# A change to a kernel

A Trainium2 kernel in Tile for eight cores. Each change is traced through the code before it is run; then its result is given, and at the end why.

## The inputs

From the reference program:

~~~python
kernel_name = 'mk_adaln_d1_jaxref_r4_c7d84d'
~~~

The reference program's inputs, by name, type and shape, before any split over the cores:

~~~text
L0_attn_x: bfloat16 [2, 2048, 256]
L0_attn_Wqkv: bfloat16 [256, 256]
L0_attn_temp: bfloat16 [16, 1]
L0_attn_Wout: bfloat16 [256, 256]
L0_attn_bout: bfloat16 [256]
L0_ffn_g1: bfloat16 [256]
L0_ffn_g2: bfloat16 [256]
L0_ffn_Wq: bfloat16 [256, 256]
L0_ffn_Wkc: bfloat16 [64, 256]
L0_ffn_Wvc: bfloat16 [64, 256]
L0_ffn_Wo: bfloat16 [256, 256]
L0_ffn_Wr: bfloat16 [8, 256]
L0_ffn_expert_bias: bfloat16 [8]
L0_ffn_sW1: bfloat16 [256, 256]
L0_ffn_sW2: bfloat16 [256, 256]
L0_ffn_sW3: bfloat16 [256, 256]
L0_ffn_eW1: bfloat16 [8, 256, 256]
L0_ffn_eW2: bfloat16 [8, 256, 256]
L0_ffn_eW3: bfloat16 [8, 256, 256]
L0_c: bfloat16 [2, 256]
L0_wmod: bfloat16 [256, 1536]
~~~

## The kernel

This version passes the check below. Parts that the changes do not touch are left out, as marked.

~~~python
from concourse import mybir
import concourse.bass as bass
from concourse.masks import make_identity
BF, F32, FR, I32 = mybir.dt.bfloat16, mybir.dt.float32, mybir.dt.float32r, mybir.dt.int32
AF = mybir.ActivationFunctionType
ALU = mybir.AluOpType
AX = mybir.AxisListType
GROUPS = [list(range(8))]
def input_shard_spec():
    return {"L0_attn_x": (None, ("core_a", "core_b", "hbm"), None)}
def kernel(tc, ins, outs):
    nc = tc.nc
    out = outs[0]
    x = ins["L0_attn_x"]
    V, S, G, T, Y = nc.vector, nc.scalar, nc.gpsimd, nc.tensor, nc.sync
    def gather(pairs, pat="R p f -> S p R f"):
        with tc.collective(replica_groups=GROUPS, shared_outs=[d for d, _ in pairs], sems=len(pairs)) as cc:
            incs = [cc.remote_dma_broadcast_einops(d, s, remote_sem=sem, repeat=pat) for (d, s), sem in zip(pairs, cc.sems)]
            for (d, _), sem, inc in zip(pairs, cc.sems, incs):
                cc.wait_inc(sem, inc, acquire=[d])
    with tc.sbuf_pool(name="const", bufs=1) as C:
        NP = tc.sbuf_pool(name="natural", bufs=1)
        NW = NP.__enter__()
        WP = tc.sbuf_pool(name="work", bufs=1)
        W = WP.__enter__()
        EP = tc.sbuf_pool(name="early", bufs=1)
        EW = EP.__enter__()
        KEEP = {"ident", "idf", "idr", "ones", "ones_f", "colf", "ebB", "gbB", "woT", "wrT", "eps5", "eps6"}
        KEEP |= {n + b for n in ("XT", "KT", "VA", "QT", "KG", "VG", "x1", "shift") for b in ("0", "1", "00", "01", "10", "11")}
        KEEP |= {"WTall"}
        EARLY = {"rows", "xt", "wmod", "n_L0_attn_Wqkv", "n_L0_attn_Wout", "tempB", "warm_src", "hind", "xn", "wqkvT", "hT", "w2", "wsb", "w2t"}
        EARLY |= {"wog", "u", "woutT", "uT", "dg", "wos", "xn20", "XG0", "SQ0", "Rb0", "wts", "hindT", "hs", "Pi", "Pin", "Pib", "dsel", "gs1", "gs2"}
        def new(shape, name, dt=F32):
            return (C if name in KEEP else EW if name in EARLY else W).tile(shape, dt, name=name)
        PSP = tc.psum_pool(name="ps1", bufs=1)
        PS = PSP.__enter__()
        def bank(tag="bk"):
            return PS.tile([128, 512], F32, name="bk" + tag, tag=tag, bufs=4 if tag == "bk" else 2)
        def bbank():
            return PS.tile([128, 1024], BF, name="wt", tag="wt", bufs=2)
        MS = tc.manual_schedule()
# ... lines 42 to 47 left out
        def load_w(name):
            t = new([128, 2, 256], "n_" + name, BF)
            Y.dma_start(out=t[:], in_=ins[name].rearrange("(m p) d -> p m d", p=128))
            return t
# ... lines 52 to 67 left out
        wo_n = load_w("L0_ffn_Wo")
# ... lines 69 to 71 left out
        wn = NW.tile([128, 3, 9, 2, 256], BF, name="wn")
        for i, sh in enumerate(("sW1", "sW3", "sW2")):
            Y.dma_start(out=wn[:, i, 8], in_=ins["L0_ffn_" + sh].rearrange("(m p) d -> p m d", p=128))
        def load_experts(eng, e0, e1, gate=None):
            for i, nm in enumerate(("eW1", "eW3", "eW2")):
                if gate is not None:
                    eng.tensor_copy(wn[0:1, i, e0, 0, 0:1], gate)
                Y.dma_start(out=wn[:, i, e0:e1], in_=ins["L0_ffn_" + nm][e0:e1].rearrange("e (m p) d -> p e m d", p=128))
# ... lines 80 to 82 left out
        ident = new([128, 128], "ident", BF)
# ... lines 84 to 93 left out
        ones_f = new([128, 128], "ones_f")
        V.memset(ones_f[:], 1.0)
        ones = new([128, 128], "ones", FR)
# ... lines 97 to 99 left out
        idf = new([128, 128], "idf")
        V.tensor_copy(idf[:], ident[:])
        idr = new([128, 128], "idr", FR)
        V.tensor_copy(idr[:], ident[:])
        def warm(n, wb=None):
            if n:
                wb = bank() if wb is None else wb
                for _ in range(n):
                    T.matmul(wb[:], warm_src[:, 0:128], warm_src[:], start=True, stop=True)
        warm(8)
        ORDER = (8, 0, 1, 2, 3, 4, 5, 6, 7)
        WI = {"eW1": 0, "eW3": 1, "eW2": 2}
        EI = {e: i for i, e in enumerate(ORDER)}
        WTall = new([128, 27 * 512], "WTall", BF)
        WT = WTall[:].rearrange("p (i w k o) -> p i w k o", i=9, w=3, k=2)
        todo = [(nm, e) for e in ORDER for nm in ("eW1", "eW3", "eW2")]
        XG = [new([128, 2, 256], f"XG{b}", FR) for b in range(2)]
        SQ = [new([128, 2, 256], f"SQ{b}", FR) for b in range(2)]
        XT = [new([128, 2, 256], f"XT{b}", FR) for b in range(2)]
        KT = [new([128, 128], f"KT{b}", FR) for b in range(2)]
        VA = [new([128, 2, 65], f"VA{b}", FR) for b in range(2)]
        QT = [new([128, 4, 256], f"QT{b}", FR) for b in range(2)]
        KG = [new([128, 8, 128], f"KG{b}", FR) for b in range(2)]
        VG = [new([128, 8, 130], f"VG{b}", FR) for b in range(2)]
        x1 = [new([128, 512], f"x1{b}") for b in range(2)]
        shift = [[new([128, 1], f"shift{b}{hp}") for hp in range(2)] for b in range(2)]
        def fill_t(alloc):
            two = [todo.pop(0) for _ in range(min(2, len(todo)))]
            if not two:
                return lambda eng: None
            p = alloc()
            for i, (nm, e) in enumerate(two):
                for k in range(2):
                    for m in range(2):
                        c = i * 4 + k * 2 + m
                        T.transpose(p[:, c * 128 : (c + 1) * 128], wn[:, WI[nm], e, m, k * 128 : (k + 1) * 128], ident[:])
            e, i0 = two[0][1], WI[two[0][0]]
            c0 = (EI[e] * 3 + i0) * 512
            dst = WTall[:, c0 : c0 + 512 * len(two)]
            def evac(eng):
                (V.tensor_copy if eng is V else S.copy)(dst, p[:, 0 : 512 * len(two)])
            return evac
        def fill(n, eng, alloc):
            for _ in range(n):
                fill_t(alloc)(eng)
        mv = new([128, 4, 2], "mv")
        rs = new([128, 4], "rs")
        nmr = new([128, 4], "nmr")
        xn = new([128, 4, 256], "xn", FR)
        def stats(b):
            sts = []
            for j in range(2):
                sts.append(W.tile([128, 6], F32, name="st", bufs=4))
                V.bn_stats(sts[j][:], xt[:, 2 * b + j, :])
            return sts
        def rstd(b, sts):
            for j in range(2):
                V.bn_aggr(mv[:, 2 * b + j, :], sts[j][:])
            sl = slice(2 * b, 2 * b + 2)
            S.activation(rs[:, sl], mv[:, sl, 1], AF.Ln, bias=eps5[:], scale=1.0)
            S.activation(rs[:, sl], rs[:, sl], AF.Exp, scale=-0.5)
        def norm1(b):
            t = 2 * b
            V.scalar_tensor_tensor(out=nmr[:, t + 1 : t + 2], in0=mv[:, t + 1, 0:1], scalar=-1.0, in1=rs[:, t + 1 : t + 2], op0=ALU.mult, op1=ALU.mult)
            V.tensor_scalar(out=xn[:, t, :], in0=xt[:, t, :], scalar1=mv[:, t, 0:1], scalar2=rs[:, t : t + 1], op0=ALU.subtract, op1=ALU.mult)
            S.activation(xn[:, t + 1, :], xt[:, t + 1, :], AF.Identity, bias=nmr[:, t + 1 : t + 2], scale=rs[:, t + 1 : t + 2])
# ... lines 166 to 190 left out
        def modulation(mps, js):
            for jm in range(js[0] * 2, js[1] * 2):
                for k in range(2):
                    T.matmul(mps[:, jm * 6 : jm * 6 + 6], wmod[:, k, jm * 128 : (jm + 1) * 128], csp[:, k].rearrange("p b s -> p (b s)"), start=(k == 0), stop=(k == 1))
        def modsum(mps, js):
            V.reduce_sum(mod[:, js[0] : js[1]].rearrange("p j m b -> p (j m b)"), mps[:, js[0] * 12 : js[1] * 12].rearrange("p (a s) -> p a s", s=3), axis=AX.X)
        pts = {}
        def xn_t(b):
            pts[b] = pts.get(b) or [bank(), bank()]
            for j in range(2):
                t = b * 2 + j
                for k in range(2):
                    T.transpose(pts[b][k][:, j * 128 : (j + 1) * 128].bitcast(FR), xn[:, t, k * 128 : (k + 1) * 128], idr[:])
# ... lines 204 to 241 left out
        V.scalar_tensor_tensor(out=gab[:], in0=sgn[:], scalar=-1.0, in1=gab[:], op0=ALU.add, op1=ALU.mult)
        gbo = new([128, 2, 2], "gbo")
        V.tensor_tensor(out=gbo[:], in0=gab[:, 0], in1=colf[:, :, 2:3].broadcast_to((128, 2, 2)), op=ALU.mult)
        AG = new([128, 2, 2], "AG")
        SG = new([128, 2, 2], "SG")
        g1bc = colf[:, :, 3:4].broadcast_to((128, 2, 2))
        V.tensor_tensor(out=AG[:], in0=A2[:], in1=g1bc, op=ALU.mult)
        V.tensor_tensor(out=SG[:], in0=mod[:, 3], in1=g1bc, op=ALU.mult)
# ... lines 250 to 255 left out
        w2 = new([128, 2, 512], "w2", BF)
        ssq = new([128, 4], "ssq")
        wsb = new([128, 256], "wsb")
        V.tensor_copy(wsb[:], wps[1][:, 256:512])
        V.scalar_tensor_tensor(out=w2[:, 1, 256:512], in0=wsb[:], scalar=1.0, in1=wsb[:], op0=ALU.mult, op1=ALU.mult, accum_out=ssq[:, 3:4])
        for m, b in ((0, 0), (0, 1), (1, 0)):
            sl = slice(b * 256, (b + 1) * 256)
            S.activation(w2[:, m, sl], wps[m][:, sl], AF.Square, accum_out=ssq[:, m * 2 + b : m * 2 + b + 1])
        gs1 = new([128, 8, 4], "gs1")
        gather([(gs1[:], ssq[:])])
        wtk = [bank(), bank()]
        for b in range(2):
            for j in range(2):
                t = b * 2 + j
                for k in range(2):
                    T.matmul(wtk[b][:, j * 256 : (j + 1) * 256], hT[:, k, t * 128 : (t + 1) * 128], wqkvT[:, k, :], start=(k == 0), stop=(k == 1))
# ... lines 272 to 277 left out
        hind4 = hind[:].rearrange("p m b h -> p (m b) h")
        V.tensor_tensor(out=hindT[:], in0=hind4, in1=tempB[:].unsqueeze(1).broadcast_to((128, 4, 16)), op=ALU.mult)
        x1p = [bank("x1p"), bank("x1p")]
        for b in range(2):
            for j in range(2):
                T.matmul(x1p[b][:, j * 256 : (j + 1) * 256], ident[:], xt[:, b * 2 + j, :], start=(j == 0), stop=False)
        def x1_bias(b):
            for j in range(2):
                for k in range(2):
                    T.matmul(x1p[b][:, j * 256 + k * 128 : j * 256 + (k + 1) * 128], ones[:], dg[:, b, k, :], start=False, stop=False)
# ... lines 288 to 295 left out
        V.tensor_tensor(out=hs[:].rearrange("p m b h -> p (m b) h"), in0=hindT[:], in1=n2[:].unsqueeze(2).broadcast_to((128, 4, 16)), op=ALU.mult)
# ... lines 297 to 308 left out
        V.tensor_tensor(out=Pi[:], in0=lv, in1=lmx[:].unsqueeze(2).broadcast_to((128, 4, 16)), op=ALU.subtract)
        S.activation(Pi[:], Pi[:], AF.Exp)
        wqT = new([128, 2, 4, 2, 64], "wqT", FR)
        def prep_wq():
            p = bbank()
            for k in range(2):
                for m in range(2):
                    T.transpose(p[:, (k * 2 + m) * 128 : (k * 2 + m + 1) * 128], wq_n[:, m, k * 128 : (k + 1) * 128], ident[:])
            S.copy(wqT[:].rearrange("p k h a d -> p (k h) a d"), p[:, 0:512].rearrange("p (c d) -> p c d", d=64).unsqueeze(2).broadcast_to((128, 8, 2, 64)))
# ... lines 318 to 333 left out
        V.tensor_tensor(out=Pib[:], in0=Pi[:], in1=lb, op=ALU.mult)
        V.tensor_tensor(out=Pin[:], in0=Pi[:], in1=lb, op=ALU.mult)
# ... lines 336 to 338 left out
        for i in range(6):
            m, b = i // 2, i % 2
            for j in range(2):
                if i < 4:
                    T.matmul(dps[:, i * 16 : (i + 1) * 16], w2t[:, b, j * 256 + m * 128 : j * 256 + (m + 1) * 128], Pib[:, b * 2 + j, :], start=(j == 0), stop=False)
            for j in range(2):
                T.matmul(dps[:, i * 16 : (i + 1) * 16], onesb[:], Pib[:, b * 2 + j, :], start=(i >= 4 and j == 0), stop=(j == 1))
        u = new([128, 4, 256], "u", FR)
        def u_(b):
            eng, src = ((V, wtk[0]), (G, wts))[b]
            eng.tensor_tensor(out=u[:, 2 * b : 2 * b + 2, :].rearrange("p t (h d) -> p t h d", d=16), in0=src[:].rearrange("p (t h d) -> p t h d", t=2, d=16), in1=Pin[:, 2 * b : 2 * b + 2, :].unsqueeze(3).broadcast_to((128, 2, 16, 16)), op=ALU.mult)
        for k in range(2):
            V.tensor_scalar_mul(dg[:, 1, k, :], idf[:], gbo[:, k, 1:2])
        dsel = new([128, 2, 4, 16], "dsel")
        E8 = 1e-8 / 8
        V.scalar_tensor_tensor(out=dsel[:, 0], in0=dps[:, 0:64].rearrange("p (i h) -> p i h", i=4), scalar=E8, in1=hind4, op0=ALU.add, op1=ALU.mult)
        V.scalar_tensor_tensor(out=dsel[:, 1].rearrange("p (m b) h -> p m (b h)", m=2), in0=dps[:, 64:96].unsqueeze(1).broadcast_to((128, 2, 32)), scalar=E8, in1=hind[:].rearrange("p m b h -> p m (b h)"), op0=ALU.add, op1=ALU.mult)
        u_(1)
        st2 = new([128, 8], "st2")
        V.reduce_sum(st2[:], dsel[:].rearrange("p a i h -> p (a i) h"), axis=AX.X)
        gs2 = new([128, 8, 8], "gs2")
        gather([(gs2[:], st2[:])])
        u_(0)
        woutT = new([128, 2, 2, 256], "woutT")
        uT = new([128, 2, 512], "uT", FR)
        for b in range(2):
            p = bank("wt")
            for k in range(2):
                for m in range(2):
                    T.transpose(p[:, k * 256 + m * 128 : k * 256 + (m + 1) * 128].bitcast(FR), wog[:, b, m, k * 128 : (k + 1) * 128], idr[:])
            S.copy(woutT[:, b].rearrange("p k o -> p (k o)"), p[:])
        x1_bias(1)
        late = fill_t(bbank)
        up = [bank(), bank()]
        for t in range(4):
            for k in range(2):
                T.transpose(up[k][:, t * 128 : (t + 1) * 128].bitcast(FR), u[:, t, k * 128 : (k + 1) * 128], idr[:])
        for k in (1, 0):
            S.copy(uT[:, k, :], up[k][:])
        s2 = new([128, 2, 4], "s2")
        V.reduce_sum(s2[:].rearrange("p a i -> p (a i)"), gs2[:].rearrange("p r f -> p f r"), axis=AX.X)
        V.reciprocal(s2[:, 0], s2[:, 0])
        nat = new([128, 2, 2], "nat")
        V.scalar_tensor_tensor(out=nat[:].rearrange("p m b -> p (m b)"), in0=s2[:, 0], scalar=-1.0, in1=s2[:, 1], op0=ALU.mult, op1=ALU.mult)
# ... lines 383 to 393 left out
        def rsqrt_act(dst, src, eps, scale, pool):
            ln = pool.tile([128, 2], F32, name="ln", bufs=2)
            S.activation(ln[:], src, AF.Ln, bias=eps, scale=scale)
            S.activation(dst, ln[:], AF.Exp, scale=-0.5)
        def front_ln(b, v):
            m2 = new([128, 2, 2], f"mv2{b}")
            sts = []
            for j in range(2):
                sts.append(W.tile([128, 6], F32, name="st", bufs=4))
                V.bn_stats(sts[j][:], v[:, j * 256 : (j + 1) * 256])
            for j in range(2):
                V.bn_aggr(m2[:, j, :], sts[j][:])
            r2 = new([128, 2], f"rs2{b}")
            rsqrt_act(r2[:], m2[:, :, 1], eps5[:], 1.0, W)
            xn2 = new([128, 2, 256], f"xn2{b}")
            nm2 = new([128, 1], f"nm2{b}")
            if b == 0:
                V.scalar_tensor_tensor(out=nm2[:], in0=m2[:, 1, 0:1], scalar=-1.0, in1=r2[:, 1:2], op0=ALU.mult, op1=ALU.mult)
                S.activation(xn2[:, 1, :], v[:, 256:512], AF.Identity, bias=nm2[:], scale=r2[:, 1:2])
            for j in range(2 - (b == 0)):
                V.tensor_scalar(out=xn2[:, j, :], in0=v[:, j * 256 : (j + 1) * 256], scalar1=m2[:, j, 0:1], scalar2=r2[:, j : j + 1], op0=ALU.subtract, op1=ALU.mult)
            return xn2
        def front_x(b, xn2, alloc):
            pt = [alloc(), alloc()]
            for k in range(2):
                for j in range(2):
                    T.transpose(pt[k][:, j * 128 : (j + 1) * 128], xn2[:, j, k * 128 : (k + 1) * 128], idf[:])
            for k in range(2):
                V.tensor_scalar(out=XG[b][:, k, :], in0=pt[k][:, 0:256], scalar1=AG[:, k, b : b + 1], scalar2=SG[:, k, b : b + 1], op0=ALU.mult, op1=ALU.add)
                if b == 0:
                    S.activation(SQ[b][:, 1 - k, :], pt[1 - k][:, 0:256], AF.Square, bias=mod[:, 3, 1 - k, b : b + 1], scale=A2[:, 1 - k, b : b + 1])
            return pt
        def front_xt(b, pt):
            for k in range(2):
                V.tensor_scalar(out=XT[b][:, k, :], in0=pt[k][:, 0:256], scalar1=A2[:, k, b : b + 1], scalar2=mod[:, 3, k, b : b + 1], op0=ALU.mult, op1=ALU.add)
        def front_kv(b, alloc):
            rp = alloc()
            for k in range(2):
                T.matmul(rp[:, 0:256], ones[:], SQ[b][:, k, :], start=(k == 0), stop=(k == 1))
            Rb = new([128, 256], f"Rb{b}", FR)
            Rl = new([128, 256], f"Rl{b}")
            S.activation(Rl[:], rp[:, 0:256], AF.Ln, bias=eps6[:], scale=1.0 / 256)
            S.activation(Rb[:], Rl[:], AF.Exp, scale=-0.5)
            Rf = Rb[:].bitcast(F32)
            kp = alloc()
            for k in range(2):
                T.matmul(kp[:, 0:256], wkT[:, k, :], XG[b][:, k, :], start=(k == 0), stop=(k == 1))
            for j in range(2):
                pr = slice(j * 64, (j + 1) * 64)
                V.tensor_tensor(out=KT[b][pr, :], in0=kp[pr, j * 128 : (j + 1) * 128], in1=Rf[pr, j * 128 : (j + 1) * 128], op=ALU.mult)
            yield
            for hp in range(2):
                qp = alloc()
                for hh in range(2):
                    for k in range(2):
                        T.matmul(qp[:, hh * 256 : (hh + 1) * 256], wqT[:, k, hp * 2 + hh].rearrange("p a d -> p (a d)"), XG[b][:, k, :], start=(k == 0), stop=(k == 1))
                V.tensor_tensor(out=QT[b][:, hp * 2 : hp * 2 + 2, :], in0=qp[:].rearrange("p (h q) -> p h q", h=2), in1=Rf.unsqueeze(1).broadcast_to((128, 2, 256)), op=ALU.mult)
                yield
            V.tensor_copy(VA[b][:, :, 64:65], ones_f[:, 0:2].unsqueeze(2))
            vp = alloc()
            for j in range(2):
                T.matmul(vp[:, 128 + j * 2 : 130 + j * 2], Rb[0:1, j * 128 : (j + 1) * 128], ones[0:1, 0:2], start=True, stop=True)
            for j in range(2):
                for k in range(2):
                    T.matmul(vp[:, j * 64 : (j + 1) * 64], XG[b][:, k, j * 128 : (j + 1) * 128], wvT[:, k, :], start=(k == 0), stop=(k == 1))
            rt = new([128, 2], f"rt{b}")
            rsrc = vp[:, 128:132].rearrange("p (t s) -> p t s", s=2)[:, :, 0]
            if b == 0:
                S.copy(rt[:], rsrc)
            else:
                V.tensor_copy(rt[:], rsrc)
            for j in range(2):
                if b == 0:
                    S.mul(VA[b][:, j, 0:64], vp[:, j * 64 : (j + 1) * 64], rt[:, j : j + 1])
                else:
                    V.tensor_scalar_mul(VA[b][:, j, 0:64], vp[:, j * 64 : (j + 1) * 64], rt[:, j : j + 1])
            gather([(KG[b][:], KT[b][:]), (VG[b][:], VA[b][:].rearrange("p j d -> p (j d)"))])
            yield
            sps, m1s = [], []
            for hp in range(2):
                sp = alloc()
                T.matmul(sp[:, 0:256], KT[b][0:64, :], QT[b][0:64, hp * 2 : hp * 2 + 2, 0:128], start=True, stop=True)
                m1 = new([128, 1], f"m1{b}{hp}", FR)
                V.reduce_max(m1[:], sp[:, 0:256], axis=AX.X)
                sps.append(sp)
                m1s.append(m1)
            yield
            for hp in range(2):
                T.matmul(sps[hp][:, 256:384], m1s[hp][:].broadcast_to((128, 128)), idr[:], start=True, stop=True)
                m2_ = new([128, 1], f"m2{b}{hp}")
                V.reduce_max(m2_[:], sps[hp][:, 256:384], axis=AX.X)
                V.tensor_scalar(out=shift[b][hp][:], in0=m2_[:], scalar1=-0.125, scalar2=40.0, op0=ALU.mult, op1=ALU.add)
        fill(1, S, bbank)
        xn2_0 = front_ln(0, x1p[0])
# ... lines 488 to 491 left out
        for i, _ in enumerate(front_kv(0, bank)):
            if i == 0:
                late(S)
            if i == 3:
                for b in (1, 0):
                    S.copy(x1[b][:], x1p[b][:])
        dgb = new([128, 2, 2, 128], "dgb", FR)
        for b in range(2):
            for k in range(2):
                G.tensor_scalar(out=dgb[:, b, k, :], in0=idf[:], scalar1=gab[:, 1, k, b : b + 1], scalar2=None, op0=ALU.mult)
        fill(1, S, bbank)
        fill(1, V, bbank)
        warm(4)
        PSP.__exit__(None, None, None)
        EP.__exit__(None, None, None)
        AP_ = tc.sbuf_pool(name="att", bufs=1, reuse_waits="tile", side="right")
        A = AP_.__enter__()
        PSP = tc.psum_pool(name="ps2", bufs=1, reuse_waits="tile")
        PS = PSP.__enter__()
        def mb():
            return PS.tile([128, 512], F32, name="m", tag="m", bufs=2)
        def mbb():
            return PS.tile([128, 1024], BF, name="mbf", tag="m", bufs=2)
        def bank1(tag):
            return PS.tile([128, 512], F32, name=tag, tag=tag, bufs=1)
        acc, osb = {}, {}
        units = [(b, hp, r) for b in range(2) for hp in range(2) for r in range(8)]
        Ps = {}
        def score(i):
            b, hp, r = units[i]
            sc = PS.tile([128, 2, 512], F32, name="sc", bufs=2)
            for j in range(2):
                pr = slice(j * 64, (j + 1) * 64)
                T.matmul(sc[:, j, :], KG[b][pr, r, :], QT[b][pr, hp * 2 : hp * 2 + 2, :], start=True, stop=True)
            P = A.tile([128, 2, 512], FR, name="P", bufs=3)
            S.activation(P[:], sc[:], AF.Exp, bias=shift[b][hp][:], scale=0.125)
            Ps[i] = P
        def pv_(i):
            b, hp, r = units[i]
            if r == 0:
                acc[b, hp] = bank1("y" if (b, hp) == (0, 1) else "acc")
            a = acc[b, hp]
            for j in range(2):
                T.matmul(a[0:65, :], VG[b][:, r, j * 65 : (j + 1) * 65], Ps[i][:, j, :], start=(r == 0 and j == 0), stop=(r == 7 and j == 1))
            if r == 7:
                osb[b, hp] = A.tile([65, 512], FR, name="osb", bufs=2)
                V.tensor_copy(osb[b, hp][:], a[0:65, :])
        L_MIN, L_MAX = 1e-28, 1e34
        def normalise(b, hp, alloc):
            ltp = alloc()
            for i in range(4):
                T.matmul(ltp[:, i * 2 : i * 2 + 2], osb[b, hp][64:65, i * 128 : (i + 1) * 128], ones[64:65, 0:2], start=True, stop=True)
            rl = A.tile([128, 8], FR, name="rl", bufs=2)
            with nc.allow_low_precision("f32r"):
                V.reciprocal(rl[:], ltp[:, 0:8])
            ge = A.tile([128, 8], F32, name="ge", bufs=2)
            V.tensor_scalar(out=ge[:], in0=ltp[:, 0:8], scalar1=L_MIN, scalar2=None, op0=ALU.is_ge)
            V.scalar_tensor_tensor(out=okl[b][:, hp * 8 : hp * 8 + 8], in0=ltp[:, 0:8], scalar=L_MAX, in1=ge[:], op0=ALU.is_le, op1=ALU.mult)
            yield
            bp = alloc()
            for i in range(4):
                T.matmul(bp[0:64, i * 128 : (i + 1) * 128], rl[:, i * 2 : i * 2 + 1].broadcast_to((128, 64)), idr[:], start=True, stop=True)
            V.tensor_mul(oT[b][:, hp, :], osb[b, hp][0:64, :].bitcast(F32), bp[0:64, :])
        def guard(b, alloc):
            cp = alloc()
            T.matmul(cp[0:2, 0:16], ones[:, 0:2], okl[b][:], start=True, stop=True)
            cnt = A.tile([1, 1], F32, name=f"cnt{b}")
            V.reduce_sum(cnt[:], cp[0:1, 0:16], axis=AX.X)
            bad = A.tile([1, 1], I32, name=f"bad{b}")
            V.tensor_scalar(out=bad[:], in0=cnt[:], scalar1=2047.5, scalar2=None, op0=ALU.is_le)
            yield
            E = mybir.EngineType
            flag = nc.values_load(bad[0:1, 0:1], engines=(E.PE, E.Activation, E.DVE))
            with tc.If(flag > 0):
                for hp in range(2):
                    qs = QT[b][:, hp * 2 : hp * 2 + 2, :]
                    mx = A.tile([128, 4, 4], F32, name="fmx", bufs=1)
                    mq = A.tile([128, 4], FR, name="fmq", bufs=1)
                    for c in range(4):
                        for g in range(4):
                            pr = slice((g % 2) * 64, (g % 2) * 64 + 64)
                            sp = alloc()
                            T.matmul(sp[:], QT[b][pr, hp * 2 + c // 2, (c % 2) * 128 : (c % 2) * 128 + 128], KG[b][pr, (g // 2) * 4 : (g // 2) * 4 + 4, :], start=True, stop=True)
                            V.reduce_max(mx[:, c, g : g + 1], sp[:], axis=AX.X)
                    V.reduce_max(mq[:], mx[:], axis=AX.X)
                    bp = alloc()
                    for c in range(4):
                        T.matmul(bp[:, c * 128 : (c + 1) * 128], mq[:, c : c + 1].broadcast_to((128, 128)), idr[:], start=True, stop=True)
                    mB = A.tile([128, 512], F32, name="fmB", bufs=1)
                    V.tensor_copy(mB[:], bp[:])
                    fo = A.tile([64, 512], F32, name="fo", bufs=1)
                    ls = A.tile([128, 512], FR, name="fls", bufs=1)
                    V.memset(fo[:], 0.0)
                    V.tensor_scalar(out=ls[:], in0=mB[:], scalar1=0.0, scalar2=None, op0=ALU.mult)
                    for r in range(8):
                        for j in range(2):
                            pr = slice(j * 64, (j + 1) * 64)
                            st = alloc()
                            T.matmul(st[:], KG[b][pr, r, :], qs[pr], start=True, stop=True)
                            P = A.tile([128, 512], FR, name="fP", bufs=1)
                            V.tensor_sub(P[:], st[:], mB[:])
                            S.activation(P[:], P[:], AF.Exp, scale=0.125)
                            pa = alloc()
                            T.matmul(pa[0:64, :], VG[b][:, r, j * 65 : j * 65 + 64], P[:], start=True, stop=True)
                            V.tensor_add(fo[:], fo[:], pa[0:64, :])
                            V.tensor_add(ls[:], ls[:], P[:])
                    lB = alloc()
                    T.matmul(lB[0:64, :], ones[:, 0:64], ls[:], start=True, stop=True)
                    V.reciprocal(mB[0:64, :], lB[0:64, :])
                    V.tensor_mul(oT[b][:, hp, :], fo[:], mB[0:64, :])
                S.preload_act_table_set("natural_log_exp_and_others" if b == 0 else "silu_and_others")
        class MoE:
            def __init__(self):
                self.h3, self.hh = {}, {}
        def rsqrt_newton(E, y, s_, n):
            v = M.tile([128, n], F32, name="nw_v", bufs=2)
            t = M.tile([128, n], F32, name="nw_t", bufs=2)
            y0 = M.tile([128, n], F32, name="nw_y", bufs=2)[:]
            V.tensor_scalar(out=v[:], in0=s_, scalar1=1.0 / 256, scalar2=1e-6, op0=ALU.mult, op1=ALU.add)
            V.tensor_scalar(out=t[:].bitcast(I32), in0=v[:].bitcast(I32), scalar1=1, scalar2=None, op0=ALU.arith_shift_right)
            V.tensor_scalar(out=y0.bitcast(I32), in0=t[:].bitcast(I32), scalar1=-1, scalar2=0x5F3759DF, op0=ALU.mult, op1=ALU.add)
            for i in range(3):
                E.tensor_tensor(out=t[:], in0=y0, in1=y0, op=ALU.mult)
                E.tensor_tensor(out=t[:], in0=t[:], in1=v[:], op=ALU.mult)
                E.tensor_scalar(out=t[:], in0=t[:], scalar1=-0.5, scalar2=1.5, op0=ALU.mult, op1=ALU.add)
                E.tensor_tensor(out=(y if i == 2 else y0), in0=t[:], in1=y0, op=ALU.mult)
        def chain(b, o, alloc):
            x2p = alloc()
            for j in range(2):
                for k in range(2):
                    T.matmul(x2p[:, j * 256 + k * 128 : j * 256 + (k + 1) * 128], XT[b][:, k, j * 128 : (j + 1) * 128], idr[:], start=(j == 0 and k == 0), stop=False)
                for h in range(4):
                    T.matmul(x2p[:, j * 256 : (j + 1) * 256], oT[b][:, h // 2, (h % 2) * 256 + j * 128 : (h % 2) * 256 + (j + 1) * 128], woT[:, h, :], start=False, stop=(h == 3 and j == 1))
            x2v = x2p[:, 0:512].rearrange("p (j d) -> p j d", j=2)
            xf = M.tile([128, 2, 256], F32, name="xf", bufs=1)
            V.tensor_copy(xf[:], x2v)
            o.x2 = M.tile([128, 2, 256], FR, name="x2", bufs=2)
            G.tensor_copy(o.x2[:], xf[:])
            yield
            ss = M.tile([128, 2], F32, name="ss", bufs=2)
            jk = M.tile([128, 2, 256], F32, name="jk", bufs=1)
            tp = alloc()
            for k in range(2):
                for j in range(2):
                    T.transpose(tp[:, k * 256 + j * 128 : k * 256 + (j + 1) * 128], xf[:, j, k * 128 : (k + 1) * 128], idf[:])
            for j in range(2):
                if b == 0:
                    V.scalar_tensor_tensor(out=jk[:, j, :], in0=xf[:, j, :], scalar=1.0, in1=xf[:, j, :], op0=ALU.mult, op1=ALU.mult, accum_out=ss[:, j : j + 1])
                else:
                    S.activation(jk[:, j, :], xf[:, j, :], AF.Square, accum_out=ss[:, j : j + 1])
            o.xfr = M.tile([128, 2, 256], FR, name="xfr", bufs=1)
# ... lines 643 to 647 left out
            r_ = M.tile([128, 2], FR, name="r_", bufs=2)
# ... lines 649 to 663 left out
            o.xfb = M.tile([128, 2, 256], BF, name="xfb", bufs=2)
            V.tensor_tensor(out=o.xfb[:], in0=o.xfr[:].bitcast(F32), in1=rbp[:, 0:256].unsqueeze(1).broadcast_to((128, 2, 256)), op=ALU.mult)
            lg = M.tile([128, 2, 8], F32, name="lg", bufs=2)
            srt = M.tile([128, 2, 8], F32, name="srt", bufs=2)
            nl = M.tile([128, 2], F32, name="nl", bufs=2)
            es = M.tile([128, 2, 8], F32, name="es", bufs=2)
            z = M.tile([128, 2], F32, name="z", bufs=2)
            m1 = M.tile([128, 2, 8], F32, name="rm1", bufs=2)
            m2 = M.tile([128, 2, 8], F32, name="rm2", bufs=2)
# ... lines 673 to 687 left out
            if b == 1:
                en = M.tile([128, 2, 8], F32, name="en", bufs=1)
# ... lines 690 to 694 left out
            d = M.tile([128, 2], F32, name="d", bufs=2)
            V.scalar_tensor_tensor(out=d[:], in0=es[:, :, 1], scalar=-1.0, in1=z[:], op0=ALU.add, op1=ALU.mult)
            yield
            tw = M.tile([128, 2], F32, name="tw", bufs=2)
            if b == 0:
                ed = M.tile([128, 2], F32, name="ed", bufs=1)
# ... lines 701 to 707 left out
            tw2 = M.tile([128, 2], F32, name="tw2", bufs=2)
            V.tensor_scalar(out=tw2[:], in0=tw[:], scalar1=-0.5, scalar2=0.5, op0=ALU.mult, op1=ALU.add)
            o.comb = M.tile([128, 2, 8], BF, name="comb", bufs=2)
# ... lines 711 to 714 left out
            o.cb = M.tile([128, 8, 256], BF, name="cb", bufs=1)
            o.xc = {}
            for e2 in range(4):
# ... lines 718 to 723 left out
                for e in (e2 * 2, e2 * 2 + 1):
                    o.xc[e] = M.tile([128, 2, 256], BF, name="xc", bufs=16)
                    G.tensor_tensor(out=o.xc[e][:], in0=o.xfb[:], in1=o.cb[:, e, :].unsqueeze(1).broadcast_to((128, 2, 256)), op=ALU.mult)
        def moe_up(b, o, ei, wide):
            e = ORDER[ei]
            if wide:
                big = PS.tile([128, 2, 512], F32, name="sc", bufs=2)
                h1, h3 = big[:, 0, :], big[:, 1, :]
            else:
                h1, h3 = mb()[:], mb()[:]
            for hp_, nm, rhs in ((h1, "eW1", o.xfb), (h3, "eW3", o.xfb if e == 8 else o.xc[e])):
                for m in range(2):
                    for k in range(2):
                        T.matmul(hp_[:, m * 256 : (m + 1) * 256], WT[:, ei, WI[nm], k, m * 128 : (m + 1) * 128], rhs[:, k, :], start=(k == 0), stop=(k == 1))
            sl = M.tile([128, 512], BF, name="sl", bufs=4)
            S.activation(sl[:], h1, AF.Silu)
            o.h3[ei] = sl, h3
        def moe_mul(b, o, ei):
            sl, h3 = o.h3.pop(ei)
            o.hh[ei] = M.tile([128, 2, 256], BF, name="hh", bufs=4)
            V.tensor_mul(o.hh[ei][:].rearrange("p m q -> p (m q)"), sl[:], h3)
        def moe_y0(b, o):
            o.y = bank1("y")
            for j in range(2):
                T.matmul(o.y[:, j * 256 : (j + 1) * 256], idr[:], o.x2[:, j, :], start=(j == 0), stop=False)
        def moe_down(b, o, ei):
            e = ORDER[ei]
            for j in range(2):
                for k in range(2):
                    T.matmul(o.y[:, j * 256 : (j + 1) * 256], o.hh[ei][:, k, j * 128 : (j + 1) * 128], WT[:, ei, 2, k, :], start=False, stop=(ei == 8 and k == 1 and j == 1))
        def finish_out(b, o):
            ov = out[b].rearrange("(r p j) d -> p r j d", p=128, j=2)
            pairs = []
            for j in range(2):
                yg = M.tile([128, 256], F32, name="yg", bufs=2)
                V.tensor_tensor(out=yg[:], in0=o.y[:, j * 256 : (j + 1) * 256], in1=gbB[:, b, :], op=ALU.mult)
                ob = M.tile([128, 256], BF, name="ob", bufs=4)
                V.tensor_add(ob[:], yg[:], x1[b][:, j * 256 : (j + 1) * 256])
                og = M.tile([128, 8, 256], BF, name=f"og{b}{j}")
                pairs.append((og[:], ob[:]))
            gather(pairs)
            for j in range(2):
                Y.dma_start(out=ov[:, :, j, :], in_=pairs[j][0])
        def front1():
            pt1 = front_x(1, xn2_1, mb)
            front_xt(1, pt1)
            for k in range(2):
                G.tensor_tensor(out=SQ[1][:, k, :], in0=XT[1][:, k, :].bitcast(F32), in1=XT[1][:, k, :].bitcast(F32), op=ALU.mult)
            yield
            for _ in front_kv(1, mb):
                yield
        def out_weights():
            woT = new([64, 4, 256], "woT", FR)
            p = mbb()
            for h in range(4):
                for m in range(2):
                    T.transpose(p[0:64, h * 256 + m * 128 : h * 256 + (m + 1) * 128], wo_n[:, m, h * 64 : (h + 1) * 64], ident[:])
            V.tensor_copy(woT[:].rearrange("p h o -> p (h o)"), p[0:64, :])
            return woT
        def router_weights():
            wrT = new([128, 2, 8], "wrT", FR)
            p = mbb()
            for k in range(2):
                T.transpose(p[:, k * 8 : (k + 1) * 8], wr_n[:, k * 128 : (k + 1) * 128], ident[0:8, 0:8])
            V.tensor_copy(wrT[:].rearrange("p k e -> p (k e)"), p[:, 0:16])
            return wrT
        def gate_rows():
            gbB = new([128, 2, 256], "gbB")
            p = mb()
            for b in range(2):
                for k in range(2):
                    T.matmul(p[:, b * 256 + k * 128 : b * 256 + (k + 1) * 128], ones[:], dgb[:, b, k, :], start=True, stop=True)
            V.tensor_copy(gbB[:].rearrange("p b d -> p (b d)"), p[:])
            return gbB
        def step(g):
            next(g, None)
        oT = [A.tile([64, 2, 512], FR, name=f"oT{b}") for b in range(2)]
        okl = [A.tile([128, 16], FR, name=f"okl{b}") for b in range(2)]
        f1 = front1()
        n00 = n01 = n10 = n11 = None
        score(0)
        score(1)
        xn2_1 = front_ln(1, x1[1])
        for i in range(16):
            score(i + 2)
            pv_(i)
            if i in (1, 5, 6, 7, 9, 11, 12):
                step(f1)
            if i == 2:
                gbB = gate_rows()
            if i == 4:
                woT = out_weights()
            if i == 8:
                wrT = router_weights()
            if i in (0, 3, 10, 14):
                fill(1, V, mbb)
            if i == 9:
                n00 = normalise(0, 0, mb)
            if i in (13, 15):
                step(n00)
        o = [MoE(), MoE()]
        n01 = normalise(0, 1, mb)
        c0 = chain(0, o[0], mb)
        g0, g1 = guard(0, mb), guard(1, mb)
        for i in range(16, 32):
            if i + 2 < 32:
                score(i + 2)
            pv_(i)
            k = i - 16
            if k == 0:
                WP.__exit__(None, None, None)
                MP = tc.sbuf_pool(name="ring", bufs=1, reuse_waits="tile")
                M = MP.__enter__()
            if k in (1, 2):
                step(n01)
            if k in (3, 4):
                step(g0)
            if k in (5, 6, 8, 9, 10, 11, 12, 13, 14, 15):
                step(c0)
            if k == 9:
                n10 = normalise(1, 0, mb)
            if k in (9, 11):
                step(n10)
            if k in (0, 3, 7, 8):
                fill(1, V, mbb)
        assert not todo
        n11 = normalise(1, 1, mb)
        c1 = chain(1, o[1], mb)
        moe_up(0, o[0], 0, True)
        step(n11)
        step(c0)
        moe_y0(0, o[0])
        moe_mul(0, o[0], 0)
        moe_up(0, o[0], 1, True)
        step(n11)
        step(g1)
        step(c0)
        step(g1)
        moe_mul(0, o[0], 1)
        moe_down(0, o[0], 0)
        step(c1)
        for ei in range(2, 9):
            moe_up(0, o[0], ei, True)
            for _ in range({2: 1, 3: 0, 4: 2, 8: 2}.get(ei, 1)):
                step(c1)
            moe_mul(0, o[0], ei)
            moe_down(0, o[0], ei - 1)
        moe_down(0, o[0], 8)
        step(c1)
        finish_out(0, o[0])
        moe_up(1, o[1], 0, True)
        step(c1)
        moe_mul(1, o[1], 0)
        moe_y0(1, o[1])
# ... lines 878 to 891 left out
~~~

## The check

Each version is built for the chip and then run in the instruction-level simulator with its race detector on. The run must end, and the outputs must be finite and agree with the reference within bounds. A version can fail by a data race, a semaphore race, a deadlock, NaN or inf, wrong values, a read of memory that it has not written, or a refusal by the build. The simulator fills memory that was never written with NaN and refuses most reads of bytes that still belong to an earlier tile. Tile gives a tile its slot at its first write; tiles of one tag take their slots in the order in which the code first writes them, while other ready work may be reordered; a deadlock over slots is found when the kernel is built. The race detector takes semaphore waits and drains, with what follows from them, as order. Queue order serves between TensorE's matmuls and transposes, except in the row-tile case below; on another engine it does not order a compute instruction's write after an earlier compute instruction's read, whatever the distance. It also counts as data races, when nothing orders them, two engines on one PSUM bank and 32-partition quadrant, reads included; two matmuls from different row tiles of one tiling mode into one bank and quadrant; and two Pool instructions in which different Q7 cores both read or both write the same 16 partitions, the cores being counted from each operand's start partition. A wait on an engine's compute instruction covers its earlier compute instructions. Most reads of SBUF or PSUM bytes last written under another tensor's name are refused, padding included.

## Change 1, to the kernel above

~~~diff
--- before.py
+++ after.py
@@ -13,10 +13,10 @@
     out = outs[0]
     x = ins["L0_attn_x"]
     V, S, G, T, Y = nc.vector, nc.scalar, nc.gpsimd, nc.tensor, nc.sync
-    def gather(pairs, pat="R p f -> S p R f"):
-        with tc.collective(replica_groups=GROUPS, shared_outs=[d for d, _ in pairs], sems=len(pairs)) as cc:
-            incs = [cc.remote_dma_broadcast_einops(d, s, remote_sem=sem, repeat=pat) for (d, s), sem in zip(pairs, cc.sems)]
-            for (d, _), sem, inc in zip(pairs, cc.sems, incs):
+    def gather(pairs):
+        with tc.collective(replica_groups=GROUPS, shared_outs=[d for d, _, _ in pairs], sems=len(pairs)) as cc:
+            incs = [cc.remote_dma_broadcast_einops(d, s, remote_sem=sem, repeat=pat) for (d, s, pat), sem in zip(pairs, cc.sems)]
+            for (d, _, _), sem, inc in zip(pairs, cc.sems, incs):
                 cc.wait_inc(sem, inc, acquire=[d])
     with tc.sbuf_pool(name="const", bufs=1) as C:
         NP = tc.sbuf_pool(name="natural", bufs=1)
@@ -117,10 +117,10 @@
         SQ = [new([128, 2, 256], f"SQ{b}", FR) for b in range(2)]
         XT = [new([128, 2, 256], f"XT{b}", FR) for b in range(2)]
         KT = [new([128, 128], f"KT{b}", FR) for b in range(2)]
-        VA = [new([128, 2, 65], f"VA{b}", FR) for b in range(2)]
+        VA = [new([128, 2, 64], f"VA{b}", FR) for b in range(2)]
         QT = [new([128, 4, 256], f"QT{b}", FR) for b in range(2)]
         KG = [new([128, 8, 128], f"KG{b}", FR) for b in range(2)]
-        VG = [new([128, 8, 130], f"VG{b}", FR) for b in range(2)]
+        VG = [new([128, 8, 2, 128], f"VG{b}", FR) for b in range(2)]
         x1 = [new([128, 512], f"x1{b}") for b in range(2)]
         shift = [[new([128, 1], f"shift{b}{hp}") for hp in range(2)] for b in range(2)]
         def fill_t(alloc):
@@ -262,7 +262,7 @@
             sl = slice(b * 256, (b + 1) * 256)
             S.activation(w2[:, m, sl], wps[m][:, sl], AF.Square, accum_out=ssq[:, m * 2 + b : m * 2 + b + 1])
         gs1 = new([128, 8, 4], "gs1")
-        gather([(gs1[:], ssq[:])])
+        gather([(gs1[:], ssq[:], "R p f -> S p R f")])
         wtk = [bank(), bank()]
         for b in range(2):
             for j in range(2):
@@ -357,7 +357,7 @@
         st2 = new([128, 8], "st2")
         V.reduce_sum(st2[:], dsel[:].rearrange("p a i h -> p (a i) h"), axis=AX.X)
         gs2 = new([128, 8, 8], "gs2")
-        gather([(gs2[:], st2[:])])
+        gather([(gs2[:], st2[:], "R p f -> S p R f")])
         u_(0)
         woutT = new([128, 2, 2, 256], "woutT")
         uT = new([128, 2, 512], "uT", FR)
@@ -449,7 +449,6 @@
                         T.matmul(qp[:, hh * 256 : (hh + 1) * 256], wqT[:, k, hp * 2 + hh].rearrange("p a d -> p (a d)"), XG[b][:, k, :], start=(k == 0), stop=(k == 1))
                 V.tensor_tensor(out=QT[b][:, hp * 2 : hp * 2 + 2, :], in0=qp[:].rearrange("p (h q) -> p h q", h=2), in1=Rf.unsqueeze(1).broadcast_to((128, 2, 256)), op=ALU.mult)
                 yield
-            V.tensor_copy(VA[b][:, :, 64:65], ones_f[:, 0:2].unsqueeze(2))
             vp = alloc()
             for j in range(2):
                 T.matmul(vp[:, 128 + j * 2 : 130 + j * 2], Rb[0:1, j * 128 : (j + 1) * 128], ones[0:1, 0:2], start=True, stop=True)
@@ -464,10 +463,10 @@
                 V.tensor_copy(rt[:], rsrc)
             for j in range(2):
                 if b == 0:
-                    S.mul(VA[b][:, j, 0:64], vp[:, j * 64 : (j + 1) * 64], rt[:, j : j + 1])
+                    S.mul(VA[b][:, j, :], vp[:, j * 64 : (j + 1) * 64], rt[:, j : j + 1])
                 else:
-                    V.tensor_scalar_mul(VA[b][:, j, 0:64], vp[:, j * 64 : (j + 1) * 64], rt[:, j : j + 1])
-            gather([(KG[b][:], KT[b][:]), (VG[b][:], VA[b][:].rearrange("p j d -> p (j d)"))])
+                    V.tensor_scalar_mul(VA[b][:, j, :], vp[:, j * 64 : (j + 1) * 64], rt[:, j : j + 1])
+            gather([(KG[b][:], KT[b][:], "R p f -> S p R f"), (VG[b][:, :, :, 0:64], VA[b][:], "R p j d -> S p R j d")])
             yield
             sps, m1s = [], []
             for hp in range(2):
@@ -495,6 +494,8 @@
             if i == 3:
                 for b in (1, 0):
                     S.copy(x1[b][:], x1p[b][:])
+        for b in range(2):
+            G.tensor_copy(VG[b][:].rearrange("p r j d -> p (r j) d")[:, :, 64:128], ones_f[:, 0:64].unsqueeze(1).broadcast_to((128, 16, 64)))
         dgb = new([128, 2, 2, 128], "dgb", FR)
         for b in range(2):
             for k in range(2):
@@ -526,39 +527,27 @@
             P = A.tile([128, 2, 512], FR, name="P", bufs=3)
             S.activation(P[:], sc[:], AF.Exp, bias=shift[b][hp][:], scale=0.125)
             Ps[i] = P
+        L_MIN, L_MAX = 1e-28, 1e34
         def pv_(i):
             b, hp, r = units[i]
             if r == 0:
-                acc[b, hp] = bank1("y" if (b, hp) == (0, 1) else "acc")
+                acc[b, hp] = bank1("acc" if hp == 0 else "y")
             a = acc[b, hp]
             for j in range(2):
-                T.matmul(a[0:65, :], VG[b][:, r, j * 65 : (j + 1) * 65], Ps[i][:, j, :], start=(r == 0 and j == 0), stop=(r == 7 and j == 1))
+                c = r * 2 + j
+                T.matmul(a[:], VG[b][:, r, j, :], Ps[i][:, j, :], start=(c == 0), stop=(c == 15))
             if r == 7:
-                osb[b, hp] = A.tile([65, 512], FR, name="osb", bufs=2)
-                V.tensor_copy(osb[b, hp][:], a[0:65, :])
-        L_MIN, L_MAX = 1e-28, 1e34
-        def normalise(b, hp, alloc):
-            ltp = alloc()
-            for i in range(4):
-                T.matmul(ltp[:, i * 2 : i * 2 + 2], osb[b, hp][64:65, i * 128 : (i + 1) * 128], ones[64:65, 0:2], start=True, stop=True)
-            rl = A.tile([128, 8], FR, name="rl", bufs=2)
-            with nc.allow_low_precision("f32r"):
-                V.reciprocal(rl[:], ltp[:, 0:8])
-            ge = A.tile([128, 8], F32, name="ge", bufs=2)
-            V.tensor_scalar(out=ge[:], in0=ltp[:, 0:8], scalar1=L_MIN, scalar2=None, op0=ALU.is_ge)
-            V.scalar_tensor_tensor(out=okl[b][:, hp * 8 : hp * 8 + 8], in0=ltp[:, 0:8], scalar=L_MAX, in1=ge[:], op0=ALU.is_le, op1=ALU.mult)
-            yield
-            bp = alloc()
-            for i in range(4):
-                T.matmul(bp[0:64, i * 128 : (i + 1) * 128], rl[:, i * 2 : i * 2 + 1].broadcast_to((128, 64)), idr[:], start=True, stop=True)
-            V.tensor_mul(oT[b][:, hp, :], osb[b, hp][0:64, :].bitcast(F32), bp[0:64, :])
+                rl = A.tile([64, 512], F32, name="rl", bufs=2)
+                V.reciprocal(rl[:], a[64:128, :])
+                V.tensor_mul(oT[b][hp * 64 : (hp + 1) * 64, :], a[0:64, :], rl[:])
+                rc = A.tile([1, 512], F32, name="rc", bufs=2)
+                G.tensor_scalar(out=rc[:], in0=rl[0:1, :], scalar1=1.0 / L_MAX, scalar2=1.0 / L_MIN, op0=ALU.max, op1=ALU.min)
+                G.tensor_tensor(out=okl[b][:, hp, :], in0=rc[:], in1=rl[0:1, :], op=ALU.is_equal)
         def guard(b, alloc):
-            cp = alloc()
-            T.matmul(cp[0:2, 0:16], ones[:, 0:2], okl[b][:], start=True, stop=True)
             cnt = A.tile([1, 1], F32, name=f"cnt{b}")
-            V.reduce_sum(cnt[:], cp[0:1, 0:16], axis=AX.X)
+            V.reduce_sum(cnt[:], okl[b][:].rearrange("p a q -> p (a q)"), axis=AX.X)
             bad = A.tile([1, 1], I32, name=f"bad{b}")
-            V.tensor_scalar(out=bad[:], in0=cnt[:], scalar1=2047.5, scalar2=None, op0=ALU.is_le)
+            V.tensor_scalar(out=bad[:], in0=cnt[:], scalar1=1023.5, scalar2=None, op0=ALU.is_le)
             yield
             E = mybir.EngineType
             flag = nc.values_load(bad[0:1, 0:1], engines=(E.PE, E.Activation, E.DVE))
@@ -592,13 +581,13 @@
                             V.tensor_sub(P[:], st[:], mB[:])
                             S.activation(P[:], P[:], AF.Exp, scale=0.125)
                             pa = alloc()
-                            T.matmul(pa[0:64, :], VG[b][:, r, j * 65 : j * 65 + 64], P[:], start=True, stop=True)
+                            T.matmul(pa[0:64, :], VG[b][:, r, j, 0:64], P[:], start=True, stop=True)
                             V.tensor_add(fo[:], fo[:], pa[0:64, :])
                             V.tensor_add(ls[:], ls[:], P[:])
                     lB = alloc()
                     T.matmul(lB[0:64, :], ones[:, 0:64], ls[:], start=True, stop=True)
                     V.reciprocal(mB[0:64, :], lB[0:64, :])
-                    V.tensor_mul(oT[b][:, hp, :], fo[:], mB[0:64, :])
+                    V.tensor_mul(oT[b][hp * 64 : (hp + 1) * 64, :], fo[:], mB[0:64, :])
                 S.preload_act_table_set("natural_log_exp_and_others" if b == 0 else "silu_and_others")
         class MoE:
             def __init__(self):
@@ -620,8 +609,8 @@
             for j in range(2):
                 for k in range(2):
                     T.matmul(x2p[:, j * 256 + k * 128 : j * 256 + (k + 1) * 128], XT[b][:, k, j * 128 : (j + 1) * 128], idr[:], start=(j == 0 and k == 0), stop=False)
-                for h in range(4):
-                    T.matmul(x2p[:, j * 256 : (j + 1) * 256], oT[b][:, h // 2, (h % 2) * 256 + j * 128 : (h % 2) * 256 + (j + 1) * 128], woT[:, h, :], start=False, stop=(h == 3 and j == 1))
+                for h in range(2):
+                    T.matmul(x2p[:, j * 256 : (j + 1) * 256], oT[b][:, h * 256 + j * 128 : h * 256 + (j + 1) * 128], woT[:, h, :], start=False, stop=(h == 1 and j == 1))
             x2v = x2p[:, 0:512].rearrange("p (j d) -> p j d", j=2)
             xf = M.tile([128, 2, 256], F32, name="xf", bufs=1)
             V.tensor_copy(xf[:], x2v)
@@ -760,7 +749,7 @@
                 ob = M.tile([128, 256], BF, name="ob", bufs=4)
                 V.tensor_add(ob[:], yg[:], x1[b][:, j * 256 : (j + 1) * 256])
                 og = M.tile([128, 8, 256], BF, name=f"og{b}{j}")
-                pairs.append((og[:], ob[:]))
+                pairs.append((og[:], ob[:], "R p f -> S p R f"))
             gather(pairs)
             for j in range(2):
                 Y.dma_start(out=ov[:, :, j, :], in_=pairs[j][0])
@@ -773,12 +762,13 @@
             for _ in front_kv(1, mb):
                 yield
         def out_weights():
-            woT = new([64, 4, 256], "woT", FR)
+            woT = new([128, 2, 256], "woT", FR)
             p = mbb()
             for h in range(4):
                 for m in range(2):
-                    T.transpose(p[0:64, h * 256 + m * 128 : h * 256 + (m + 1) * 128], wo_n[:, m, h * 64 : (h + 1) * 64], ident[:])
-            V.tensor_copy(woT[:].rearrange("p h o -> p (h o)"), p[0:64, :])
+                    c = (h % 2) * 256 + m * 128
+                    T.transpose(p[h // 2 * 64 : h // 2 * 64 + 64, c : c + 128], wo_n[:, m, h * 64 : (h + 1) * 64], ident[:])
+            V.tensor_copy(woT[:].rearrange("p h o -> p (h o)"), p[:, 0:512])
             return woT
         def router_weights():
             wrT = new([128, 2, 8], "wrT", FR)
@@ -797,10 +787,9 @@
             return gbB
         def step(g):
             next(g, None)
-        oT = [A.tile([64, 2, 512], FR, name=f"oT{b}") for b in range(2)]
-        okl = [A.tile([128, 16], FR, name=f"okl{b}") for b in range(2)]
+        oT = [A.tile([128, 512], FR, name=f"oT{b}") for b in range(2)]
+        okl = [A.tile([1, 2, 512], F32, name=f"okl{b}") for b in range(2)]
         f1 = front1()
-        n00 = n01 = n10 = n11 = None
         score(0)
         score(1)
         xn2_1 = front_ln(1, x1[1])
@@ -817,12 +806,7 @@
                 wrT = router_weights()
             if i in (0, 3, 10, 14):
                 fill(1, V, mbb)
-            if i == 9:
-                n00 = normalise(0, 0, mb)
-            if i in (13, 15):
-                step(n00)
         o = [MoE(), MoE()]
-        n01 = normalise(0, 1, mb)
         c0 = chain(0, o[0], mb)
         g0, g1 = guard(0, mb), guard(1, mb)
         for i in range(16, 32):
@@ -834,28 +818,19 @@
                 WP.__exit__(None, None, None)
                 MP = tc.sbuf_pool(name="ring", bufs=1, reuse_waits="tile")
                 M = MP.__enter__()
-            if k in (1, 2):
-                step(n01)
-            if k in (3, 4):
+            if k in (2, 3):
                 step(g0)
-            if k in (5, 6, 8, 9, 10, 11, 12, 13, 14, 15):
+            if k in (4, 5, 7, 8, 9, 10, 11, 12, 13, 14):
                 step(c0)
-            if k == 9:
-                n10 = normalise(1, 0, mb)
-            if k in (9, 11):
-                step(n10)
-            if k in (0, 3, 7, 8):
+            if k in (0, 1, 6, 7):
                 fill(1, V, mbb)
         assert not todo
-        n11 = normalise(1, 1, mb)
         c1 = chain(1, o[1], mb)
         moe_up(0, o[0], 0, True)
-        step(n11)
         step(c0)
         moe_y0(0, o[0])
         moe_mul(0, o[0], 0)
         moe_up(0, o[0], 1, True)
-        step(n11)
         step(g1)
         step(c0)
         step(g1)
~~~

### Trace

1. The hunks in order.
- `gather` takes a pattern per pair.
- `VA` becomes [128,2,64]. `VG` becomes [128,8,2,128] FR.
- The calls for `gs1` and `gs2` pass the old pattern.
- `front_kv` loses the ones column, and the V gather targets `VG[b][:, :, :, 0:64]`.
- A Pool copy writes ones into columns 64:128 of both `VG` tiles.
- `pv_` writes 128 PSUM partitions, uses tag `acc` for hp 0 and `y` for hp 1, and takes over normalisation through `rl`, `rc`, `okl`.
- `guard` sums `okl` directly; its fallback re-indexes `VG` and `oT`.
- `chain` contracts 128 rows in 2 trips instead of 64 rows in 4.
- `finish_out` passes the pattern.
- `woT`, `oT`, `okl` change shape.
- The `normalise` steps go; the `g0`, `c0` and fill trips move.

2. Who writes every byte of `VG` before `pv_` reads `VG[b][:, r, j, :]`? The gather covers columns 0:64 for R = 0..7, j = 0..1. The Pool copy views the tile as (128,16,128) and writes 64:128 of all 16 blocks, for both b, before `score(0)`. The source `ones_f[:, 0:64]` is filled by the early memset and lives in the kept pool. Pool already converts F32 to FR in `G.tensor_copy(o.x2[:], xf[:])`, both operands being SBUF. 64 + 64 = 128 columns, so nothing stays unwritten.

3. Can the ones write race with peers' remote writes? For b=0 the copy comes after `cc.wait_inc(..., acquire=[d])` in code. For b=1 it comes before the gather run by `front1` at i=9. In both cases the byte ranges are disjoint: each destination run is 256 B at 512 B pitch. Pattern `R p j d -> S p R j d` against a [128,8,2,64] destination and a [128,2,64] source matches axis by axis. One rank's part is partition, j, d, with the partition leading and d contiguous, so no later dim steps partitions. Gather 0's sends precede the Pool copy; no cycle forms with gather 1.

4. Does the accumulator hold the right thing? At r=0, j=0, c=0 starts the bank; at r=3, j=1, c=7 accumulates; at r=7, j=1, c=15 stops. The stationary operand is 128 keys by 128 columns: 64 V columns and 64 ones. Rows 0:64 get the numerator and rows 64:128 all get the same sum L. The start flag covers all four quadrants, as the output does.

5. Tags `acc` and `y`, one bank each: (0,0) acc, (0,1) y, (1,0) acc, (1,1) y, then `moe_y0(0)` y, then `moe_y0(1)` y. Could `moe_y0(0)` wait on something behind it? The (1,1) accumulator is read last by the two V instructions of `pv_(31)`, which precede it in code. Banks: m 2, sc 4, acc 1, y 1, total 8, unchanged. No slot cycle.

6. Operands of the new tail. `V.reciprocal(rl[:], a[64:128, :])` reads PSUM and writes F32 SBUF at partition 0, so no low-precision permission is at stake. `V.tensor_mul(oT[b][hp*64:...], a[0:64, :], rl[:])` has one PSUM and one SBUF tensor, within the Trainium skill's PSUM limit of one PSUM input for VectorE. For hp=1 the output starts at partition 64 while the inputs start at 0. The skill's held-instruction model treats an output quadrant separately from the inputs; the hang clause needs two SBUF inputs in different quadrants, and here only one is in SBUF. In the fallback, `fo` and `mB` both start at 0.

7. The Pool pair reads `rl[0:1, :]` and `rc`, all SBUF at partition 0, so the same Q7 core serves both. Tile puts the waits between V, Pool and V. Does the flag keep its meaning? rl = 1/L; clipping to [1e-34, 1e28] and testing equality gives 1 for L within [1e-28, 1e34]. For L = 0, the clip turns infinity into 1e28, unequal, 0. Both bounds are normal fp32. Row 0 stands for all rows because step 4 found them equal. Sum: 2 × 512 = 1024 per b, against 1023.5. The old 2047.5 matched 128 × 16 = 2048. Whether Pool takes `is_equal` here the Trainium skill does not say; an ordinary elementwise compare is plausible.

8. Head mapping. Head h = hp·2 + hh. `oT` row hp·64 + d, column hh·256 + q. `out_weights`: h=0 goes to rows 0:64, columns 0; h=1 to rows 0:64, column 256; h=3 to rows 64:128, column 256. So `woT[hp*64+d, hh, :]` pairs with `oT[:, hh*256 + ...]`. In `chain`, h is hh and the 128-row contraction sums both hp. The stop is at h=1, j=1. The copy reads `p[:, 0:512]`: both row halves, two h%2 blocks and two m blocks, all written.

9. Do the transposes break PSUM rules? Each contracts 128 input partitions, so all span the full row group; only column tiles differ (0 and 64). Unit-step runs of 128 bf16 elements are aligned pairs, so every element lands at its own address. V reads after them through the tile's dependency.

10. Schedule. `okl[0]` and `oT[0]` are complete after `pv_(15)`; `g0` runs at k=2,3, before `c0` at k=4. `c0` has ten trips in the loop, as before, then two after it. Fills: four before i=16 and four at k = 0,1,6,7, the same counts, so `assert not todo` is untouched. The order c0, c0, fill, c0, fill on tag `m` is the old one shifted by a trip; removing `normalise` only drops allocations. Score tiles of `front_kv` are held from i=11 to i=12, with no `m` allocation between. `M` exists from k=0, before k=4. Chain is partly left out; its printed pieces keep their order.

11. Space with C, natural, ring and att live. C: WTall 27648, VG 16384, QT 8192, KG 8192, XT 4096, x1 4096, woT 2048, gbB 2048, KT 1024, VA 1024, small constants about 2700: about 77450. Natural: wn 27648. Att: P 12288, rl 4096, rc 4096, oT 4096, okl 8192, fallback 8192 plus small: about 41200. Ring printed: 61440 plus about 1500 small. Total about 209200 B against roughly 212992 B usable. About 3.7 KiB remain, out of which `ebB` and left-out ring tiles must come. The growth is near 14 KiB, so this is tight but not shown to overflow.

12. Weighing. No wrong index, unordered access or slot cycle is found. The riskiest access is the strided remote write into `VG[..., 0:64]` beside the local ones; disjoint columns and the acquire wait close it. The open risks are a build refusal for space, which unseen tiles decide, and a refused operand form. The forecast is a pass with moderate confidence.

Verdict before the run: it passes the check (chance of passing: 68 in 100).

### Result

The version was refused by the build.

~~~text
AssertionError: tensor_tensor on nc.gpsimd: is_equal with in0 dt.float32, in1 dt.float32 and out dt.float32 has no Pool-engine datapath: with a floating-point out the Pool engine runs only pow, or add, subtract and mult on floating-point inputs (neuron-cc: NCC_IBIR766 "the Pool engine only supports pow/add/subtract/mult for float TensorTensor", or NCC_IXCG966 / NCC_IXCG083 when in0 is a 32- or 64-bit integer); use nc.vector.tensor_tensor
~~~

## Trying a fix

Step 7 left open whether Pool takes `is_equal`; the build now answers. The message names `tensor_tensor` on `nc.gpsimd` with `is_equal`, `in0`, `in1` and out all float32. The change added one such call, `G.tensor_tensor(out=okl[b][:, hp, :], in0=rc[:], in1=rl[0:1, :], op=ALU.is_equal)`: `rc`, `rl` and `okl` are F32 tiles. It is first reached at `pv_(7)`. With a floating-point output Pool's `tensor_tensor` runs only pow, or add, subtract and mult on floating-point inputs. The repair needs the same exact comparison, yielding 0 or 1 in float32 for `guard` to sum. VectorE supplies it, as the message advises, with shapes, clip and threshold kept. The `G.tensor_scalar` before it was accepted. The other printed Pool `tensor_tensor` calls use `mult`, so no second place has this slip.

~~~diff
--- before.py
+++ after.py
@@ -543,5 +543,5 @@
                 rc = A.tile([1, 512], F32, name="rc", bufs=2)
                 G.tensor_scalar(out=rc[:], in0=rl[0:1, :], scalar1=1.0 / L_MAX, scalar2=1.0 / L_MIN, op0=ALU.max, op1=ALU.min)
-                G.tensor_tensor(out=okl[b][:, hp, :], in0=rc[:], in1=rl[0:1, :], op=ALU.is_equal)
+                V.tensor_tensor(out=okl[b][:, hp, :], in0=rc[:], in1=rl[0:1, :], op=ALU.is_equal)
         def guard(b, alloc):
             cnt = A.tile([1, 1], F32, name=f"cnt{b}")
~~~

VectorE compares the same SBUF rows, both starting at partition 0, so neither the operator nor the quadrants object. Tile orders it after the Pool clip and before the sum in `guard`; the clip waits only for `rl`, so no cycle arises. No byte of space is added. The main risk is hidden behind this refusal: the pools are allotted later and step 11 leaves about 3.7 KiB for unprinted tiles. A pass is somewhat more likely than not. Chance of passing: 66 in 100.

The patched version passed the check.

The run confirms the cure: with the comparison on `V` the build accepts it and the whole check passes, so space hid no second fault; the patched version was not run on a chip. Only that comparison leaves Pool, which gives up its offload from VectorE. One forecast clause is false: "the clip waits only for `rl`". `rc` has `bufs=2` over four units, so the third clip also waits for the first comparison; no cycle arises. No other printed place needs mending.

## Why change 1 failed

The rule comes from the builder's message: it judges the engine, the two-tensor form, the operation and the dtypes together, and equality is outside what Pool's float form takes. Before the change nothing met the rule, because the kernel's printed comparisons, `ALU.is_ge` and `ALU.is_le`, were issued from `V` and its printed Pool two-tensor calls multiply.

On a chip. The build refuses this version, so no program exists and nothing reaches a chip.

The trace in hindsight. Step 7 went wrong. It reached the very instruction and settled for "an ordinary elementwise compare is plausible", which stood in for a check of opcode, form and dtype on that engine.

The printed code gave a warning short of proof: the new line was the first printed Pool comparison of two tensors. The rule itself is stated by the message, so the code alone makes the line suspect rather than refused.

Step 12 did list "a refused operand form" as an open risk, but it did not name the instruction that step 7 had left unchecked, and it still forecast a pass. Step 11 left space as a possible refusal; the patched version adds no tile and passes, so space was not the fault.

To carry over. When a change puts an elementwise operation on Pool, check the operation together with the instruction form and dtypes: by this message a float-output `tensor_tensor` there runs only pow, or add, subtract and mult on float inputs.
